# A change to a kernel

A Trainium2 kernel in raw Bass for eight cores. Each change is traced through the code before it is run; then its result is given, and at the end why.

## The inputs

From the reference program:

~~~python
kernel_name = 'mk_recurrent_d1_jaxref_4096_7d1c74'
def setup_inputs(seed: int = 0):
    np.random.seed(seed)
    _w = jnp.asarray
    def _L0_attn_setup():
        import jax, jax.numpy as jnp
        import numpy as np
        from jax import lax
        BLOCK_LEN = 128
        NEG_INF = -1000000000.0
        key = jax.random.key(seed)
        ks = jax.random.split(key, 8)
        N, L, Dm = (2, 8192, 4096)
        W, H, dh = (1024, 16, 64)
        s = lambda fan: 1.0 / np.sqrt(fan)
        return {'inputs': jax.random.normal(ks[0], (N, L, Dm), jnp.float32), 'conv_w': jax.random.normal(ks[1], (3, Dm, 3 * W), jnp.float32) * s(3 * Dm), 'conv_b': jnp.zeros((3 * W,), jnp.float32), 'wq': jax.random.normal(ks[2], (W, H, dh), jnp.float32) * s(W), 'bq': jnp.zeros((H, dh), jnp.float32), 'wk': jax.random.normal(ks[3], (W, H, dh), jnp.float32) * s(W), 'bk': jnp.zeros((H, dh), jnp.float32), 'wv': jax.random.normal(ks[4], (W, H, dh), jnp.float32) * s(W), 'bv': jnp.zeros((H, dh), jnp.float32), 'wo': jax.random.normal(ks[5], (H, dh, W), jnp.float32) * s(H * dh), 'bo': jnp.zeros((W,), jnp.float32), 'proj_w': jax.random.normal(ks[6], (W, Dm), jnp.float32) * s(W), 'proj_b': jnp.zeros((Dm,), jnp.float32)}
    _L0_attn_in = _L0_attn_setup()
    def _L0_ffn_setup():
        import jax, jax.numpy as jnp
        import numpy as np
        K_TOP = 8
        key = jax.random.key(seed)
        k1, k2, k3 = jax.random.split(key, 3)
        B, S, H, E = (4, 4096, 4096, 64)
        hidden_states = jax.random.normal(k1, (B, S, H), dtype=jnp.float32)
        router_weight = jax.random.normal(k2, (E, H), dtype=jnp.float32)
        router_bias = jnp.zeros((E,), dtype=jnp.float32)
        expert_bias = jax.random.normal(k3, (E, H), dtype=jnp.float32) * 0.1
        return {'hidden_states': hidden_states, 'router_weight': router_weight, 'router_bias': router_bias, 'expert_bias': expert_bias}
    _L0_ffn_in = _L0_ffn_setup()
    _d = {
        "L0_attn_inputs": _L0_attn_in["inputs"],
        "L0_attn_conv_w": _L0_attn_in["conv_w"],
        "L0_attn_conv_b": _L0_attn_in["conv_b"],
        "L0_attn_wq": _L0_attn_in["wq"],
        "L0_attn_bq": _L0_attn_in["bq"],
        "L0_attn_wk": _L0_attn_in["wk"],
        "L0_attn_bk": _L0_attn_in["bk"],
        "L0_attn_wv": _L0_attn_in["wv"],
        "L0_attn_bv": _L0_attn_in["bv"],
        "L0_attn_wo": _L0_attn_in["wo"],
        "L0_attn_bo": _L0_attn_in["bo"],
        "L0_attn_proj_w": _L0_attn_in["proj_w"],
        "L0_attn_proj_b": _L0_attn_in["proj_b"],
        "L0_ffn_router_weight": _L0_ffn_in["router_weight"],
        "L0_ffn_router_bias": _L0_ffn_in["router_bias"],
        "L0_ffn_expert_bias": _L0_ffn_in["expert_bias"],
    }
    _x0 = _d["L0_attn_inputs"]
    _d["L0_attn_inputs"] = jax.random.normal(jax.random.fold_in(jax.random.key(seed), 1), (2, 4096, 4096), dtype=_x0.dtype)
    del _x0
    return _d
~~~

## The kernel

This version passes the check below. Parts that the changes do not touch are left out, as marked.

~~~python
import contextlib
import numpy as np
import concourse.bass as bass
import concourse.mybir as mybir
from concourse.bass_utils import run_bass_kernel_spmd
F32 = mybir.dt.float32
BF16 = mybir.dt.bfloat16
AF = mybir.ActivationFunctionType
ALU = mybir.AluOpType
AX = mybir.AxisListType
D = 4096
NCH = 32
EPS = 1e-5
NF = 3
NU = 3
LOOK = 2
UNITS = 8
B_V = 0
B_F = 131072
B_U = B_F + NF * 6144
B_CV = B_U + NU * 4096
CVR = 8
B_KH = B_CV + CVR * 2048
B_TA = B_KH + 16384
B_TB = B_TA + 2048
B_PB = B_TB + 2048
B_PT = B_PB + 2048
B_QR = B_PT + 2048
AL_BYTES = B_QR + 2048
class Sem:
    def __init__(self, es, nc, name):
        self.h = es.enter_context(nc.semaphore(name))
        self.n = 0
class Eng:
    def __init__(self, sem):
        self.sem = sem
        self.ops = []
        self.got = {}
    def wait(self, *toks):
        for t in toks:
            if t is None:
                continue
            s, v = t
            if self.got.get(s.h.name, 0) >= v:
                continue
            self.got[s.h.name] = v
            self.ops.append(lambda e, s=s, v=v: e.wait_ge(s.h, v))
    def do(self, f, *toks, tok=False):
        self.wait(*toks)
        if not tok:
            self.ops.append(f)
            return None
        self.sem.n += 1
        self.ops.append(lambda e: f(e).then_inc(self.sem.h, 1))
        return (self.sem, self.sem.n)
    def dma(self, sem, out, in_, *toks):
        self.wait(*toks)
        sem.n += 16
        self.ops.append(lambda e: e.dma_start(out=out, in_=in_).then_inc(sem.h, 16))
        return (sem, sem.n)
    def run(self, e):
        for f in self.ops:
            f(e)
def build_program():
    nc = bass.Bass("TRN2", target_bir_lowering=False)
    def din(name, shape):
        return nc.dram_tensor(name, shape, F32, kind="ExternalInput").ap()
# ... lines 68 to 72 left out
    d_wv = din("wv", [1024, 1024])
    d_wo = din("wo", [1024, 1024])
    d_pw = din("pw", [1024, D])
    d_rw = din("rw", [128, 2048])
    d_eb = din("eb", [64, D])
# ... lines 78 to 83 left out
    d_rb = din("rbT", [128, 1])
    d_i128 = din("i128", [128, 128])
    d_mask4 = din("mask4", [128, 512])
    d_ones = din("ones2", [2, 128])
    d_out = nc.dram_tensor("out", [8, 128, D], F32, kind="ExternalOutput").ap()
    def dint(name, shape):
        return nc.dram_tensor(name, shape, BF16, kind="Internal").ap()
    d_qh = dint("qhs", [128, 8192])
    d_pt = dint("pts", [16, 128, 1024])
    d_wvb = dint("wvs", [1024, 1024])
    d_wob = dint("wos", [1024, 1024])
    d_pwb = dint("pws", [1024, D])
    d_ebb = dint("ebs", [64, D])
    d_pbs = nc.dram_tensor("pbs", [2, 32, 128], BF16, kind="Internal").ap()
    with contextlib.ExitStack() as es:
        def sb(name, shape, dt):
            return es.enter_context(nc.sbuf_tensor(name, shape, dt))
        t_i128 = sb("tI128", [128, 128], BF16)
        t_i128f = sb("tI128f", [128, 128], F32)
        t_mask4 = sb("tMask4", [128, 512], BF16)
        t_ones = sb("tOnes", [66, 128], BF16)
        t_pb = sb("tPb", [32, 128], F32)
        t_pbh = sb("tPbh", [32, 128], BF16)
        t_pbl = sb("tPbl", [32, 128], BF16)
# ... lines 108 to 111 left out
        t_boT = sb("tBoT", [128, 8], F32)
# ... lines 113 to 126 left out
        AL = sb("AL", [128, AL_BYTES // 2], BF16)
        PS = es.enter_context(nc.psum_tensor("PS", [128, 4096], F32))
        def bfv(off, cols, parts=128):
            return AL[0:parts, off // 2:off // 2 + cols]
        def f32v(off, cols, parts=128):
            return AL[0:parts, off // 2:off // 2 + 2 * cols].bitcast(F32)
        def bank(b, n=1):
            return PS[:, 512 * b:512 * (b + n)]
        xn = f32v(B_V, 8 * D).rearrange("p (j f) -> p j f", j=8)
        vreg = bfv(B_V, 65536).rearrange("p (j c f) -> p j c f", j=8, c=NCH)
        fsl = [f32v(B_F + 6144 * i, 1536).rearrange("p (t f) -> p t f", t=3) for i in range(NF)]
        fq = [f32v(B_F + 6144 * i, 1024) for i in range(NF)]
# ... lines 139 to 141 left out
        kh = bfv(B_KH, 8192).rearrange("p (c t) -> p c t", c=8)
# ... lines 143 to 145 left out
        rwT = f32v(B_CV, 2048).rearrange("p (c e) -> p c e", c=NCH)
# ... lines 147 to 154 left out
        ts8 = f32v(B_KH + 6464, 8)
        def vslice(c0, n):
            return [vreg[:, j, c0:c0 + n, :].rearrange("p c f -> p (c f)") for j in range(8)]
        wvb = vslice(0, 4)
        wob = vslice(4, 4)
        ptl = [vreg[:, n // 2, 8 + 4 * (n % 2):12 + 4 * (n % 2), :].rearrange("p c f -> p (c f)")
               for n in range(16)]
        vh = vslice(16, 4)
        pwx = vslice(20, 12)
        pwb = [[z[:, 1024 * i:1024 * i + 1024] for z in pwx] for i in range(3)] + [wvb]
        oT = [kh[:, c, :] for c in range(8)]
        ao = cvr
        pbf = bfv(B_PB, 1024)
        pts = bfv(B_PT, 1024)
        qr = [bfv(B_QR + 1024 * i, 512).rearrange("p (q t) -> p q t", q=4) for i in range(2)]
        ebv = bfv(B_U, D, 64)
        pbhl = AL[64:66, B_U // 2:B_U // 2 + D]
        xg = [f32v(B_F + 4096 * i, 1024) for i in range(4)]
        gw = [vreg[:, i, 8:16, :].rearrange("p c f -> p (c f)").bitcast(F32) for i in range(4)]
        sem = {}
        def S(name):
            if name not in sem:
                sem[name] = Sem(es, nc, name)
            return sem[name]
        PE, DV, AC, GP, SY = (Eng(S(n)) for n in ("cPE", "cDV", "cAC", "cGP", "cSY"))
        def mm(out, lhsT, rhs, start, stop, *toks, tok=False, skip=False):
            return PE.do(lambda e: e.matmul(out, lhsT, rhs, start=start, stop=stop,
                                            skip_group_check=skip), *toks, tok=tok)
        def tr(out, in_, ident, *toks, tok=False):
            return PE.do(lambda e: e.transpose(out, in_, ident), *toks, tok=tok)
        def tt(eng, out, a, b, op, *toks, tok=True):
            return eng.do(lambda e: e.tensor_tensor(out, a, b, op), *toks, tok=tok)
        def act(out, in_, func, *toks, bias=0.0, scale=1.0, accum=None, tok=True):
            if accum is None:
                return AC.do(lambda e: e.activation(out, in_, func, bias=bias, scale=scale),
                             *toks, tok=tok)
            return AC.do(lambda e: e.activation(out, in_, func, bias=bias, scale=scale,
                                                accum_out=accum), *toks, tok=tok)
        k_xe = SY.dma(S("sXE"), xe, d_xe)
        k_x = [[SY.dma(S(f"sX{j}{h}"), xn[:, j, 2048 * h:2048 * h + 2048],
                       d_x[j][:, 2048 * h:2048 * h + 2048]) for h in range(2)]
               for j in (0, 4, 1, 5, 2, 6, 3, 7)]
        k_x = [k_x[i] for i in (0, 2, 4, 6, 1, 3, 5, 7)]
        k_i128f = AC.dma(S("sC0"), t_i128f[:], d_i128)
        for t, d in ((t_cbT, d_cb), (t_bqT, d_bq), (t_bkT, d_bk),
                     (t_bvT, d_bv), (t_boT, d_bo), (t_rbT, d_rb), (t_pb, d_pb)):
            AC.dma(S("sC1"), t[:], d)
        AC.dma(S("sC1"), rwT.rearrange("p c e -> p (c e)"), d_rw)
        k_c1 = (S("sC1"), S("sC1").n)
        for t, d in ((t_i128[:], d_i128), (t_mask4[:], d_mask4), (t_ones[64:66, :], d_ones)):
            GP.dma(S("sC2"), t, d)
        k_c2 = (S("sC2"), S("sC2").n)
        k_eps = DV.do(lambda e: e.memset(t_eps[:], 4.0 * EPS), tok=True)
        def ln_stats(j, src, rows, loads, c0, c1):
            s0 = 48 * j
            k = None
            for c in range(c0, c1):
                k = DV.do(lambda e, c=c: e.bn_stats(stats[rows, s0 + 6 * c:s0 + 6 * c + 6],
                                                    src[rows, 512 * c:512 * c + 512]),
                          loads[c * len(loads) // 8], tok=(c == 7))
            return k
        def ln_var(j, rows, k):
            s0 = 48 * j
            k = DV.do(lambda e: e.bn_aggr(t_mv[rows, 2 * j:2 * j + 2], stats[rows, s0:s0 + 48]),
                      k, tok=True)
            return act(t_sd[rows, j:j + 1], t_mv[rows, 2 * j + 1:2 * j + 2], AF.Sqrt, k, k_eps,
                       bias=t_eps[rows, :], scale=4.0)
        def ln_coef(j, rows, k):
            k = DV.do(lambda e: e.reciprocal(t_rh[rows, j:j + 1], t_sd[rows, j:j + 1]), k, tok=True)
            return DV.do(lambda e: e.tensor_scalar(t_nmh[rows, j:j + 1], t_mv[rows, 2 * j:2 * j + 1],
                                                   t_rh[rows, j:j + 1], -1.0, ALU.mult, ALU.mult),
                         k, tok=True)
        def ln_apply(j, src, rows, k, n):
            w = D // n
            out = []
            for q in range(n):
                sl = src[rows, w * q:w * q + w]
                out.append(act(sl, sl, AF.Identity, k, bias=t_nmh[rows, j:j + 1],
                               scale=t_rh[rows, j:j + 1]))
            return out
# ... lines 235 to 241 left out
        all_r = slice(0, 128)
        k_xn = [None] * 8
        k_sd = None
# ... lines 245 to 250 left out
            k_sd = ln_var(j, all_r, ln_stats(j, xn[:, j, :], all_r, k_x[j], 2, 8))
            if i == 1:
                k_edge = act(t_edge[:], PS[:, 0:64], AF.Identity, k_ed)
        k_xn[7] = ln_apply(7, xn[:, 7, :], all_r, ln_coef(7, all_r, k_sd), 4)
        stream = []
        for p in range(24):
            for g in range(UNITS):
                if g == 2 and p in (8, 16):
                    stream += [("q" if p == 8 else "k", 0, i) for i in range(UNITS)]
                stream.append(("conv", p, g))
        f_free = [[k_ed] for _ in range(NF)]
        u_free = [None] * NU
        tb_free = [None]
        u_ready = [None] * len(stream)
        def prep(n):
            if n >= len(stream):
                return
            kind, p, g = stream[n]
            f, u = n % NF, n % NU
            if kind == "conv":
                k = SY.dma(S(f"sF{f}"), fsl[f].rearrange("p t f -> p (t f)"), d_cw[p, g], *f_free[f])
                us = usl[u].rearrange("p v c f -> p v (c f)")
                k1 = act(us[:, 0::3, :], fsl[f][:, 0::2, :], AF.Copy, k, u_free[u], scale=2.0)
                st = tb
                k2 = tt(DV, st, fsl[f][:, 0, :], fsl[f][:, 2, :], ALU.add, k, tb_free[0])
                tt(DV, us[:, 1, :], st, fsl[f][:, 1, :], ALU.add, k2, u_free[u], tok=False)
                k3 = tt(DV, us[:, 2, :], st, fsl[f][:, 1, :], ALU.subtract)
                f_free[f] = [k1, k3]
                tb_free[0] = k3
                u_ready[n] = [k1, k3]
            else:
                src = d_wq if kind == "q" else d_wk
                k = SY.dma(S(f"sF{f}"), fq[f], src[g], *f_free[f])
                k1 = DV.do(lambda e: e.tensor_copy(uq[u], fq[f]), k, u_free[u], tok=True)
                f_free[f] = [k1]
                u_ready[n] = [k1]
        drip = []
        def dripped(n):
            for _ in range(n):
                if drip:
                    drip.pop(0)()
# ... lines 292 to 296 left out
        k_eo = [None] * NCH
# ... lines 298 to 300 left out
        rd = {}
        u_next = 0
        def h2(a):
            return a.rearrange("p (h f) -> p h f", h=2)
        b_free = [None] * 4
        k_m = [None] * 4
        def conv0(n, cc):
            _, p, g = stream[n]
            u = n % NU
            c = 4 * g + cc
            PE.wait(*u_ready[n])
            PE.wait(*k_v[c])
            for v in (1, 2, 0, 3):
                k_m[v] = mm(h2(bank(v)), usl[u][:, v, cc, :], vreg[:, 2 * v:2 * v + 2, c, :],
                            c == 0, c == NCH - 1, tok=(cc == 3 and (v == 3 or g == UNITS - 1)))
            if cc == 3:
                u_free[u] = k_m[3]
        def conv_unit(n):
            _, p, g = stream[n]
            u = n % NU
            PE.wait(*u_ready[n])
            for v in (1, 2, 0, 3):
                if g == 0:
                    PE.wait(b_free[v])
                for cc in range(4):
                    k_m[v] = mm(h2(bank(v)), usl[u][:, v, cc, :],
                                vreg[:, 2 * v:2 * v + 2, 4 * g + cc, :],
                                g == 0 and cc == 0, g == UNITS - 1 and cc == 3,
                                tok=(cc == 3 and (v == 3 or g == UNITS - 1)))
            u_free[u] = k_m[3]
            return k_m[3]
        PE.wait(k_edge)
        for n in range(LOOK):
            prep(n)
        for st_ in range(NCH + 3):
            c = st_
            if c < NCH:
                i = c % 2
                for j in range(4):
                    k = tr(bE[:, 128 * j:128 * j + 128], xn[:, j, 128 * c:128 * c + 128],
# ... lines 341 to 354 left out
                def vout(v):
                    return vreg[:, 2 * v:2 * v + 2, c, :]
# ... lines 357 to 362 left out
            if 0 <= c < NCH:
                i = c % 2
                mm(p_lg[0:64, :], rwT[:, c, :], esb[i][:, 0:512], c == 0, c == NCH - 1,
                   k_eo[c][0], k_c1, skip=True)
                k_rt[c] = mm(p_lg[64:128, :], rwT[:, c, :], osb[i][:, 1:513], c == 0, c == NCH - 1,
                             k_eo[c][1], tok=True, skip=True)
                eo_free[i] = [*k_v[c], k_rt[c]]
# ... lines 370 to 378 left out
        k_pbs = SY.dma(S("sPB"), d_pbs[1], t_pbl[:])
# ... lines 380 to 383 left out
        def each(f, n, *toks):
            k = None
            for j in range(n):
                k = DV.do(lambda e, j=j: f(e, j), *toks, tok=(j == n - 1))
            return k
        def router_pe1(pb_):
            k = None
            for j in range(4):
                k = tr(pb_[:, 128 * j:128 * j + 128], lgT[:, 128 * j:128 * j + 128],
                       t_i128f[:], k_lgfree, tok=(j == 3))
            rd["k"] = DV.do(lambda e: e.tensor_copy(
                lgt.rearrange("p (e j f) -> p j e f", e=2, j=4),
                pb_.rearrange("p (j e f) -> p j e f", e=2, j=4)), k, tok=True)
            return rd["k"]
        def r_max():
            rd["k"] = DV.do(lambda e: e.reduce_max(nm8, lgt3, axis=AX.X, negate=True), rd["k"], tok=True)
        def r_sub():
            rd["k"] = each(lambda e, j: e.tensor_scalar(lgt3[:, j, :], lgt3[:, j, :],
                                                        nm8[:, j:j + 1], None, ALU.add), 8, rd["k"])
        def r_exp():
            rd["k"] = act(lgt, lgt, AF.Exp, rd["k"])
        def r_top():
            rd["k"] = each(lambda e, j: e.max(t8a3[:, j, :], lgt3[:, j, :]), 8, rd["k"])
        def r_sum():
            DV.do(lambda e: e.reduce_sum(ts8, t8a3, axis=AX.X), rd["k"])
            k = DV.do(lambda e: e.reduce_sum(rs8, lgt3, axis=AX.X), tok=True)
            rd["k"] = DV.do(lambda e: e.reciprocal(rs8, rs8), k, tok=True)
# ... lines 411 to 420 left out
        def r_norm():
            rd["k"] = each(lambda e, j: e.tensor_scalar(lgt3[:, j, :], lgt3[:, j, :],
                                                        rs8[:, j:j + 1], None, ALU.mult), 8, rd["k"])
# ... lines 424 to 435 left out
        def b8(z):
            return z.rearrange("p (b t) -> p b t", b=8)
        def eo(z, e):
            return z.rearrange("p (b e t) -> p b e t", b=8, e=2)[:, :, e, :]
        def evac(p):
            i = p % CVR
            ka = act(ta, bank(1), AF.Identity, k_m[1], cv_tok.get(p - 1), bias=t_cbT[:, p:p + 1])
            kb = tt(DV, tb, bank(2), ta, ALU.add, k_m[2], ka, tb_free[0])
            kd = tt(DV, ta, ta, bank(2), ALU.subtract)
            k0 = tt(DV, eo(cvr[i], 0), b8(bank(0)), b8(tb), ALU.add, k_m[0], kb, cv_free[i])
            k3 = tt(DV, eo(cvr[i], 1), b8(ta), b8(bank(3)), ALU.subtract, k_m[3], kd)
            b_free[:] = [k0, ka, kd, k3]
            cv_tok[p] = k3
            tb_free[0] = k0
        def proj_unit(n, kind, g, cv0):
            u = n % NU
            pr = 4 + 2 * (g % 2)
            PE.wait(*u_ready[n])
            PE.wait(pj_free[g % 2])
            k = None
            for kc in range(8):
                for h in range(2):
                    k = mm(bank(pr + h), uq[u][:, 128 * kc:128 * kc + 128],
                           cvr[(cv0 + kc) % CVR][:, 512 * h:512 * h + 512],
                           kc == 0, kc == 7, cv_tok[cv0 + kc], tok=(kc == 7 and h == 1))
            u_free[u] = k
            bias, sc = (t_bqT, 0.125) if kind == "q" else (t_bkT, 1.0)
            for h in range(2):
                ke = act(kh[:, g, 512 * h:512 * h + 512], bank(pr + h), AF.Identity, k, kh_free[0],
                         k_bq, bias=bias[:, g:g + 1], scale=sc)
            pj_free[g % 2] = ke
            for kc in range(8):
                cv_free[(cv0 + kc) % CVR] = k
            return ke
# ... lines 470 to 472 left out
        def blk2(a, b):
            return a[:, 128 * b:128 * b + 128]
        bS = [bank(4), bank(5)]
        bS2 = bank(4, 2)
        bT = bank(6).bitcast(BF16)
        NHB = 16
        a = [dict() for _ in range(NHB)]
        s_at = [1 + 37 * n // 10 for n in range(NHB)]
        at = {}
        kq_ld = [None] * (NHB + 2)
        def q_load(n):
            if n < NHB:
                b, h = divmod(n, 2)
                src = d_qh.rearrange("p (c t) -> p c t", c=8)[:, 4 * h:4 * h + 4,
                                                              128 * b:128 * b + 128]
                kq_ld[n] = GP.dma(S(f"sQR{n % 2}"), qr[n % 2], src, k_qsp,
                                  a[n - 2]["s1"] if n >= 2 else None)
        def at_s(n):
            b, h = divmod(n, 2)
            if n == 0:
                PE.wait(k_kh, k_c2)
            else:
                PE.wait(a[n - 1]["nrm"])
            PE.wait(kq_ld[n])
            for par in range(2):
                mm(bS[par], t_i128[:], t_mask4[:], True, False)
            for q in range(4):
                for par in range(2):
                    rows = slice(64 * par, 64 * par + 64)
                    a[n][f"s{par}"] = mm(bS[par][:, 128 * q:128 * q + 128], qr[n % 2][rows, q, :],
                                         blk2(kh[:, 4 * h + q, :], b)[rows], False, q == 3,
                                         tok=(q == 3))
            q_load(n + 2)
        def at_max(n):
            for par in range(2):
                o = 16 * (n % 2) + 4 * par
                a[n][f"max{par}"] = DV.do(lambda e, par=par, o=o: e.reduce_max(
                    t_nm[:, o:o + 4], bS[par].rearrange("p (q t) -> p q t", q=4),
                    axis=AX.X, negate=True), a[n][f"s{par}"], tok=True)
        def at_exp(n, par):
            for q in range(4):
                o = 16 * (n % 2) + 4 * par + q
                z = bS[par][:, 128 * q:128 * q + 128]
                a[n]["exp"] = act(z, z, AF.Exp, a[n][f"max{par}"], bias=t_nm[:, o:o + 1],
                                  accum=t_rs[:, o:o + 1], tok=(q == 3))
        def at_nrm(n):
            o = 16 * (n % 2)
            k = DV.do(lambda e: e.reciprocal(t_rr[:, o:o + 8], t_rs[:, o:o + 8]), a[n]["exp"], tok=True)
            if n >= 1:
                DV.wait(a[n - 1]["t"])
            a[n]["nrm"] = tt(DV, pbf.rearrange("p (q t) -> p q t", q=8),
                             bS2.rearrange("p (q t) -> p q t", q=8),
                             t_rr[:, o:o + 8].unsqueeze(2).to_broadcast([128, 8, 128]), ALU.mult, k)
        def at_t(n):
            PE.wait(a[n]["nrm"])
            if n >= 1:
                PE.wait(a[n - 1]["pts"])
            for z in range(8):
                a[n]["t"] = tr(bT[:, 128 * z:128 * z + 128], pbf[:, 128 * z:128 * z + 128],
                               t_i128[:], tok=(z == 7))
        def at_pts(n):
            if n >= 1:
                AC.wait(a[n - 1]["sp"])
            a[n]["pts"] = act(pts, bT, AF.Copy, a[n]["t"])
            a[n]["sp"] = GP.dma(S("sPS"), d_pt[n], pts, a[n]["pts"])
        def side_pe(slot):
            for n in range(NHB):
                if s_at[n] + 3 == slot:
                    at_t(n)
            for n in range(NHB):
                if s_at[n] == slot:
                    at_s(n)
        def side_rest(slot):
            for n in range(NHB):
                if s_at[n] + 3 == slot:
                    at_pts(n)
                if s_at[n] + 1 == slot:
                    at_exp(n, 1)
                    at_nrm(n)
                if s_at[n] == slot:
                    at_max(n)
                    at_exp(n, 0)
        def cast_w(p):
            w = (k_unit[-1],)
            if p == 1:
                for kc in range(8):
                    r = slice(128 * kc, 128 * kc + 128)
                    rd["wv"] = GP.dma(S("sWV"), d_wvb[r, :], d_wv[r, :], *w)
            elif p == 2:
                for kc in range(8):
                    r = slice(128 * kc, 128 * kc + 128)
                    rd["wo"] = GP.dma(S("sWO"), d_wob[r, :], d_wo[r, :], *w)
                rd["eb"] = GP.dma(S("sEB"), d_ebb, d_eb)
            elif 3 <= p < 11:
                r = slice(128 * (p - 3), 128 * (p - 3) + 128)
                rd["pw"] = GP.dma(S("sPW"), d_pwb[r, :], d_pw[r, :], *w)
        evac(0)
        k_unit = [k_m[3]]
        k_unit23 = []
        slot = None
        PE.wait(k_lgfree)
        for n in range(UNITS, len(stream)):
            kind, p, g = stream[n]
            prep(n + LOOK)
            if kind == "conv":
                if g == 0:
                    cast_w(p)
                if g == 1:
                    if p == 1:
                        router_pe1(bank(5))
# ... lines 583 to 585 left out
                dripped(1)
                if slot is not None:
                    side_pe(slot)
                k_unit.append(conv_unit(n))
                if p == 23:
                    k_unit23.append(k_unit[-1])
                if slot is not None:
                    side_rest(slot)
                    slot += 1
                if g == UNITS - 1:
                    evac(p)
            else:
                if g == 0:
                    kh_free[0] = rd["wm"] if kind == "q" else k_qsp
                    pj_free = [rd["wm"], rd["wm"]]
                k_kh = proj_unit(n, kind, g, 0 if kind == "q" else 8)
                if g == UNITS - 1:
                    if kind == "q":
                        k_qsp = SY.dma(S("sQS"), d_qh, kh.rearrange("p c t -> p (c t)"), k_kh)
                        q_load(0)
                        q_load(1)
                    else:
                        slot = 0
        for kc in range(8):
            k_wv = GP.dma(S("sWVL"), wvb[kc], d_wvb[128 * kc:128 * kc + 128, :], k_unit23[0], rd["wv"])
        k_pt = [SY.dma(S(f"sPT{n}"), ptl[n], d_pt[n], k_unit23[3], a[n]["sp"]) for n in range(NHB)]
        for kc in range(8):
            k_wo = SY.dma(S("sWOL"), wob[kc], d_wob[128 * kc:128 * kc + 128, :], k_unit23[1], rd["wo"])
        k_eb = SY.dma(S("sEBL"), ebv, d_ebb, k_unit23[7], rd["eb"])
        for i in range(2):
            k_pb = SY.dma(S("sPB2"), pbhl[i:i + 1, :],
                          d_pbs[i].rearrange("(o a) b -> o (a b)", o=1), k_pbs)
        def load_pw(i, *toks):
            for kc in range(8):
                k = SY.dma(S(f"sPWL{i}"), pwb[i][kc],
                           d_pwb[128 * kc:128 * kc + 128, 1024 * i:1024 * i + 1024], *toks, rd["pw"])
            return k
        PE.wait(a[NHB - 1]["nrm"], a[NHB - 1]["pts"], k_wv)
        vfree = [(), ()]
        k_vh = []
        def values(b):
            pr = 4 + 2 * (b % 2)
            PE.wait(*vfree[b % 2])
            for h in range(2):
                for kc in range(8):
                    k = mm(bank(pr + h), blk2(cvr[kc], b), wvb[kc][:, 512 * h:512 * h + 512],
                           kc == 0, kc == 7, cv_tok[16 + kc], tok=(kc == 7))
                if h == 0:
                    ke0 = act(vh[b][:, 0:512], bank(pr), AF.Copy, k)
                else:
                    ke1 = DV.do(lambda e: e.tensor_copy(vh[b][:, 512:1024], bank(pr + 1)), k, tok=True)
            vfree[b % 2] = (ke0, ke1)
            k_vh.append((ke0, ke1))
            return k
        def at_pv(n):
            b, h = divmod(n, 2)
            dst = bank(n % 2)
            PE.wait(k_pt[n], k_vh[b][h])
            PE.wait(*(b_free if n < 2 else [a[n - 2]["o"]]))
            for q in range(4):
                for par in range(2):
                    hd = 2 * (4 * h + q) + par
                    z = 512 * par + 128 * q
                    k = mm(dst[64 * par:64 * par + 64, 128 * q:128 * q + 128],
                           vh[b][:, 64 * hd:64 * hd + 64], ptl[n][:, z:z + 128],
                           True, True, tok=(q == 3 and par == 1), skip=True)
            a[n]["pv"] = k
            bias = t_bvT[:, 4 * h:4 * h + 4].unsqueeze(2).to_broadcast([128, 4, 128])
            a[n]["o"] = tt(DV, kh[:, 4 * h:4 * h + 4, 128 * b:128 * b + 128],
                           dst.rearrange("p (j t) -> p j t", j=4), bias, ALU.add, k,
                           a[NHB - 1]["s0"], a[NHB - 1]["s1"])
        k_ao = {}
        w_free = [None, None]
        def wo_group(G):
            PE.wait(a[8 * G + 7]["o"], k_wo)
            for c in range(8):
                dst = bank(2 + c % 2)
                PE.wait(w_free[c % 2])
                for kc in range(8):
                    k = mm(dst, wob[kc][:, 128 * c:128 * c + 128], oT[kc][:, 512 * G:512 * G + 512],
                           kc == 0, kc == 7, tok=(kc == 7))
                out = ao[c].rearrange("p (e k t) -> p k e t", e=2, k=8)[:, 4 * G:4 * G + 4]
                src = dst.rearrange("p (k e t) -> p k e t", k=4, e=2)
                if c % 2 == 0:
                    w_free[0] = act(out, src, AF.Identity, k, k_vpe, bias=t_boT[:, c:c + 1])
                else:
                    w_free[1] = DV.do(lambda e, out=out, src=src, c=c: e.tensor_scalar(
                        out, src, t_boT[:, c:c + 1], None, ALU.add), k, k_vpe, tok=True)
            k_ao[G] = (w_free[0], w_free[1])
        for b in range(8):
            k_vpe = values(b)
            if b:
                at_pv(2 * b - 2)
                at_pv(2 * b - 1)
        wo_group(0)
        at_pv(14)
        at_pv(15)
        wo_group(1)
        last = a[NHB - 1]
        NM = 32
        NX = 4
        def piece(m):
            i, r = divmod(m, 8)
            return r // 2 + 4 * (r % 2), i
# ... lines 690 to 692 left out
        s_tok = [None] * NM
        m_tok = [None] * NM
        o_tok = [None] * NM
        w_tok = [None] * NM
        def load(m):
            if m < NM:
                t, i = piece(m)
                w = (o_tok[m - NX],) if m >= NX else f_free[0] + f_free[1] + f_free[2]
                x_tok[m] = SY.dma(S(f"sXG{m % NX}"), xg[m % NX],
                                  d_x[t][:, 1024 * i:1024 * i + 1024], *w)
        def finish(m):
            t, ci = piece(m)
            i = m % 4
            m_tok[m] = tt(DV, gw[i], bank(4 * (m % 2), 2), gw[i], ALU.mult, g_tok[m], s_tok[m])
            o_tok[m] = tt(GP, gw[i], gw[i], xg[i], ALU.add, m_tok[m], x_tok[m])
            load(m + NX)
            w_tok[m] = SY.dma(S(f"sOUT{i}"), d_out[t][:, 1024 * ci:1024 * ci + 1024], gw[i], o_tok[m])
        k_pwl = [load_pw(0, k_unit23[7])]
        for m in range(NX):
            load(m)
        k_pwl += [load_pw(1), load_pw(2), load_pw(3, k_vpe)]
        PE.wait(last["o"], a[NHB - 2]["o"], *vfree[0], *vfree[1], k_eb, k_pb)
        DV.wait(last["pv"], rd["sc"])
        for m in range(NM):
            t, ci = piece(m)
            i = m % 4
            sb0 = 4 * (m % 2)
            if m >= 2:
                PE.wait(z_tok[m - 2], m_tok[m - 2])
            PE.wait(*k_ao[0], *k_ao[1], k_pwl[ci])
            for h in range(2):
                c0 = 1024 * ci + 512 * h
                kg = mm(bank(sb0 + 2 + h), t_wmT[:, 128 * t:128 * t + 128], ebv[:, c0:c0 + 512],
                        True, True, tok=(h == 1))
            for h in range(2):
                c0 = 1024 * ci + 512 * h
                for kc in range(8):
                    mm(bank(sb0 + h), ao[kc][:, 128 * t:128 * t + 128],
                       pwb[ci][kc][:, 512 * h:512 * h + 512], kc == 0, False)
                s_tok[m] = mm(bank(sb0 + h), t_ones[64:66, :], pbhl[:, c0:c0 + 512], False, True,
                              tok=(h == 1))
            z_tok[m] = DV.do(lambda e, i=i, t=t, sb0=sb0: e.scalar_tensor_tensor(
                gw[i], xg[i], t_sc[:, t:t + 1], bank(sb0 + 2, 2), ALU.mult, ALU.add),
                x_tok[m], kg, w_tok[m - 4] if m >= 4 else None, tok=True)
            g_tok[m] = act(gw[i], gw[i], AF.Silu, z_tok[m], bias=t_scb[:, t:t + 1])
            if m >= 1:
                finish(m - 1)
        finish(NM - 1)
        SY.wait(*w_tok[NM - 4:])
        with nc.Block() as blk:
            blk.sync(SY.run)
# ... lines 744 to 748 left out
def _prep(inputs):
    f32 = np.float32
    def arr(name):
        return np.asarray(inputs[name], f32)
    def cont(z):
        return np.ascontiguousarray(z)
# ... lines 755 to 757 left out
    def heads(name):
        return cont(arr(name).reshape(8, 128, 8, 128).transpose(2, 1, 0, 3).reshape(8, 128, 1024))
    pos = np.concatenate([2 * np.arange(64), 2 * np.arange(64) + 1])
    m1 = np.where(pos[None, :] <= pos[:, None], f32(0.0), f32(-1e9)).astype(f32)
    common = dict(
        cw=cw, wq=heads("L0_attn_wq"), wk=heads("L0_attn_wk"),
        wv=cont(arr("L0_attn_wv").reshape(1024, 1024)),
        wo=cont(arr("L0_attn_wo").reshape(1024, 1024)),
        pw=cont(arr("L0_attn_proj_w")),
        rw=cont(arr("L0_ffn_router_weight").reshape(64, 32, 128).transpose(2, 1, 0).reshape(128, 2048)),
        eb=cont(arr("L0_ffn_expert_bias")),
# ... lines 769 to 774 left out
        rbT=cont(np.tile(arr("L0_ffn_router_bias").reshape(64, 1), (2, 1))),
        i128=np.eye(128, dtype=f32),
        mask4=cont(np.concatenate([m1] * 4, axis=1)),
        ones2=np.ones((2, 128), f32),
    )
    zrow = np.zeros((1, D), f32)
    maps = []
# ... lines 782 to 802 left out
~~~

## The check

Each version is built for the chip and then run in the instruction-level simulator with its race detector on. The run must end, and the outputs must be finite and agree with the reference within bounds. A version can fail by a data race, a semaphore race, a deadlock, NaN or inf, wrong values, a read of memory that it has not written, or a refusal by the build. The simulator fills memory that was never written with NaN and refuses most reads of bytes that still belong to an earlier tile.

## Change 1, to the kernel above

~~~diff
--- before.py
+++ after.py
@@ -84,16 +84,12 @@
     d_rb = din("rbT", [128, 1])
     d_i128 = din("i128", [128, 128])
     d_mask4 = din("mask4", [128, 512])
-    d_ones = din("ones2", [2, 128])
+    d_ones = din("ones2", [64, 128])
     d_out = nc.dram_tensor("out", [8, 128, D], F32, kind="ExternalOutput").ap()
     def dint(name, shape):
         return nc.dram_tensor(name, shape, BF16, kind="Internal").ap()
     d_qh = dint("qhs", [128, 8192])
     d_pt = dint("pts", [16, 128, 1024])
-    d_wvb = dint("wvs", [1024, 1024])
-    d_wob = dint("wos", [1024, 1024])
-    d_pwb = dint("pws", [1024, D])
-    d_ebb = dint("ebs", [64, D])
     d_pbs = nc.dram_tensor("pbs", [2, 32, 128], BF16, kind="Internal").ap()
     with contextlib.ExitStack() as es:
         def sb(name, shape, dt):
@@ -101,7 +97,7 @@
         t_i128 = sb("tI128", [128, 128], BF16)
         t_i128f = sb("tI128f", [128, 128], F32)
         t_mask4 = sb("tMask4", [128, 512], BF16)
-        t_ones = sb("tOnes", [66, 128], BF16)
+        t_ones = sb("tOnes", [128, 128], BF16)
         t_pb = sb("tPb", [32, 128], F32)
         t_pbh = sb("tPbh", [32, 128], BF16)
         t_pbl = sb("tPbl", [32, 128], BF16)
@@ -155,21 +151,22 @@
         ts8 = f32v(B_KH + 6464, 8)
         def vslice(c0, n):
             return [vreg[:, j, c0:c0 + n, :].rearrange("p c f -> p (c f)") for j in range(8)]
-        wvb = vslice(0, 4)
+        wvb = [kh[:, c, :] for c in range(8)]
+        oT = vslice(0, 4)
         wob = vslice(4, 4)
         ptl = [vreg[:, n // 2, 8 + 4 * (n % 2):12 + 4 * (n % 2), :].rearrange("p c f -> p (c f)")
                for n in range(16)]
         vh = vslice(16, 4)
         pwx = vslice(20, 12)
         pwb = [[z[:, 1024 * i:1024 * i + 1024] for z in pwx] for i in range(3)] + [wvb]
-        oT = [kh[:, c, :] for c in range(8)]
         ao = cvr
         pbf = bfv(B_PB, 1024)
         pts = bfv(B_PT, 1024)
         qr = [bfv(B_QR + 1024 * i, 512).rearrange("p (q t) -> p q t", q=4) for i in range(2)]
         ebv = bfv(B_U, D, 64)
-        pbhl = AL[64:66, B_U // 2:B_U // 2 + D]
-        xg = [f32v(B_F + 4096 * i, 1024) for i in range(4)]
+        pbhl = AL[64:128, B_U // 2:B_U // 2 + D]
+        stg = [f32v(B_F + 4096 * i, 1024) for i in range(4)]
+        xg = [vreg[:, 4 + i, 8:16, :].rearrange("p c f -> p (c f)").bitcast(F32) for i in range(4)]
         gw = [vreg[:, i, 8:16, :].rearrange("p c f -> p (c f)").bitcast(F32) for i in range(4)]
         sem = {}
         def S(name):
@@ -195,13 +192,13 @@
                        d_x[j][:, 2048 * h:2048 * h + 2048]) for h in range(2)]
                for j in (0, 4, 1, 5, 2, 6, 3, 7)]
         k_x = [k_x[i] for i in (0, 2, 4, 6, 1, 3, 5, 7)]
+        k_rw = SY.dma(S("sRW"), rwT.rearrange("p c e -> p (c e)"), d_rw)
         k_i128f = AC.dma(S("sC0"), t_i128f[:], d_i128)
         for t, d in ((t_cbT, d_cb), (t_bqT, d_bq), (t_bkT, d_bk),
                      (t_bvT, d_bv), (t_boT, d_bo), (t_rbT, d_rb), (t_pb, d_pb)):
             AC.dma(S("sC1"), t[:], d)
-        AC.dma(S("sC1"), rwT.rearrange("p c e -> p (c e)"), d_rw)
         k_c1 = (S("sC1"), S("sC1").n)
-        for t, d in ((t_i128[:], d_i128), (t_mask4[:], d_mask4), (t_ones[64:66, :], d_ones)):
+        for t, d in ((t_i128[:], d_i128), (t_mask4[:], d_mask4), (t_ones[64:128, :], d_ones)):
             GP.dma(S("sC2"), t, d)
         k_c2 = (S("sC2"), S("sC2").n)
         k_eps = DV.do(lambda e: e.memset(t_eps[:], 4.0 * EPS), tok=True)
@@ -224,10 +221,10 @@
             return DV.do(lambda e: e.tensor_scalar(t_nmh[rows, j:j + 1], t_mv[rows, 2 * j:2 * j + 1],
                                                    t_rh[rows, j:j + 1], -1.0, ALU.mult, ALU.mult),
                          k, tok=True)
-        def ln_apply(j, src, rows, k, n):
+        def ln_apply(j, src, rows, k, n, qs=None):
             w = D // n
             out = []
-            for q in range(n):
+            for q in range(n) if qs is None else qs:
                 sl = src[rows, w * q:w * q + w]
                 out.append(act(sl, sl, AF.Identity, k, bias=t_nmh[rows, j:j + 1],
                                scale=t_rh[rows, j:j + 1]))
@@ -251,13 +248,25 @@
             k_sd = ln_var(j, all_r, ln_stats(j, xn[:, j, :], all_r, k_x[j], 2, 8))
             if i == 1:
                 k_edge = act(t_edge[:], PS[:, 0:64], AF.Identity, k_ed)
-        k_xn[7] = ln_apply(7, xn[:, 7, :], all_r, ln_coef(7, all_r, k_sd), 4)
+        k_co7 = ln_coef(7, all_r, k_sd)
+        k_xn[7] = ln_apply(7, xn[:, 7, :], all_r, k_co7, 4, [0])
+        W_AT = {30: 0, 34: 1, 38: 2, 42: 3, 53: 4, 55: 5, 57: 6, 59: 7}
         stream = []
+        ui = []
+        nu = 0
+        slot = -1000
         for p in range(24):
             for g in range(UNITS):
                 if g == 2 and p in (8, 16):
                     stream += [("q" if p == 8 else "k", 0, i) for i in range(UNITS)]
+                    slot = 0 if p == 16 else slot
+                if slot in W_AT:
+                    stream.append(("w", 0, W_AT[slot]))
                 stream.append(("conv", p, g))
+                slot += 1
+        for kind, _, _ in stream:
+            ui.append(nu % NU)
+            nu += kind != "w"
         f_free = [[k_ed] for _ in range(NF)]
         u_free = [None] * NU
         tb_free = [None]
@@ -266,7 +275,7 @@
             if n >= len(stream):
                 return
             kind, p, g = stream[n]
-            f, u = n % NF, n % NU
+            f, u = n % NF, ui[n]
             if kind == "conv":
                 k = SY.dma(S(f"sF{f}"), fsl[f].rearrange("p t f -> p (t f)"), d_cw[p, g], *f_free[f])
                 us = usl[u].rearrange("p v c f -> p v (c f)")
@@ -278,6 +287,11 @@
                 f_free[f] = [k1, k3]
                 tb_free[0] = k3
                 u_ready[n] = [k1, k3]
+            elif kind == "w":
+                k = SY.dma(S(f"sF{f}"), fq[f], d_wv[128 * g:128 * g + 128, :], *f_free[f])
+                rd["wv"] = GP.do(lambda e: e.tensor_copy(wvb[g], fq[f]), k, a[7 if g < 4 else 15]["s0"],
+                                 a[7 if g < 4 else 15]["s1"], tok=True)
+                f_free[f] = [rd["wv"]]
             else:
                 src = d_wq if kind == "q" else d_wk
                 k = SY.dma(S(f"sF{f}"), fq[f], src[g], *f_free[f])
@@ -306,7 +320,7 @@
         k_m = [None] * 4
         def conv0(n, cc):
             _, p, g = stream[n]
-            u = n % NU
+            u = ui[n]
             c = 4 * g + cc
             PE.wait(*u_ready[n])
             PE.wait(*k_v[c])
@@ -317,7 +331,7 @@
                 u_free[u] = k_m[3]
         def conv_unit(n):
             _, p, g = stream[n]
-            u = n % NU
+            u = ui[n]
             PE.wait(*u_ready[n])
             for v in (1, 2, 0, 3):
                 if g == 0:
@@ -330,10 +344,12 @@
             u_free[u] = k_m[3]
             return k_m[3]
         PE.wait(k_edge)
-        for n in range(LOOK):
-            prep(n)
         for st_ in range(NCH + 3):
             c = st_
+            if c in (1, 2):
+                prep(c - 1)
+            if c in (3, 4, 5):
+                k_xn[7] += ln_apply(7, xn[:, 7, :], all_r, k_co7, 4, [c - 2])
             if c < NCH:
                 i = c % 2
                 for j in range(4):
@@ -363,7 +379,7 @@
             if 0 <= c < NCH:
                 i = c % 2
                 mm(p_lg[0:64, :], rwT[:, c, :], esb[i][:, 0:512], c == 0, c == NCH - 1,
-                   k_eo[c][0], k_c1, skip=True)
+                   k_eo[c][0], k_rw, skip=True)
                 k_rt[c] = mm(p_lg[64:128, :], rwT[:, c, :], osb[i][:, 1:513], c == 0, c == NCH - 1,
                              k_eo[c][1], tok=True, skip=True)
                 eo_free[i] = [*k_v[c], k_rt[c]]
@@ -448,7 +464,7 @@
             cv_tok[p] = k3
             tb_free[0] = k0
         def proj_unit(n, kind, g, cv0):
-            u = n % NU
+            u = ui[n]
             pr = 4 + 2 * (g % 2)
             PE.wait(*u_ready[n])
             PE.wait(pj_free[g % 2])
@@ -477,18 +493,18 @@
         bT = bank(6).bitcast(BF16)
         NHB = 16
         a = [dict() for _ in range(NHB)]
-        s_at = [1 + 37 * n // 10 for n in range(NHB)]
+        s_at = [1 + 33 * n // 10 for n in range(NHB)]
         at = {}
         kq_ld = [None] * (NHB + 2)
         def q_load(n):
             if n < NHB:
-                b, h = divmod(n, 2)
+                h, b = divmod(n, 8)
                 src = d_qh.rearrange("p (c t) -> p c t", c=8)[:, 4 * h:4 * h + 4,
                                                               128 * b:128 * b + 128]
                 kq_ld[n] = GP.dma(S(f"sQR{n % 2}"), qr[n % 2], src, k_qsp,
                                   a[n - 2]["s1"] if n >= 2 else None)
         def at_s(n):
-            b, h = divmod(n, 2)
+            h, b = divmod(n, 8)
             if n == 0:
                 PE.wait(k_kh, k_c2)
             else:
@@ -552,22 +568,7 @@
                 if s_at[n] == slot:
                     at_max(n)
                     at_exp(n, 0)
-        def cast_w(p):
-            w = (k_unit[-1],)
-            if p == 1:
-                for kc in range(8):
-                    r = slice(128 * kc, 128 * kc + 128)
-                    rd["wv"] = GP.dma(S("sWV"), d_wvb[r, :], d_wv[r, :], *w)
-            elif p == 2:
-                for kc in range(8):
-                    r = slice(128 * kc, 128 * kc + 128)
-                    rd["wo"] = GP.dma(S("sWO"), d_wob[r, :], d_wo[r, :], *w)
-                rd["eb"] = GP.dma(S("sEB"), d_ebb, d_eb)
-            elif 3 <= p < 11:
-                r = slice(128 * (p - 3), 128 * (p - 3) + 128)
-                rd["pw"] = GP.dma(S("sPW"), d_pwb[r, :], d_pw[r, :], *w)
         evac(0)
-        k_unit = [k_m[3]]
         k_unit23 = []
         slot = None
         PE.wait(k_lgfree)
@@ -575,8 +576,6 @@
             kind, p, g = stream[n]
             prep(n + LOOK)
             if kind == "conv":
-                if g == 0:
-                    cast_w(p)
                 if g == 1:
                     if p == 1:
                         router_pe1(bank(5))
@@ -586,41 +585,52 @@
                 dripped(1)
                 if slot is not None:
                     side_pe(slot)
-                k_unit.append(conv_unit(n))
+                k = conv_unit(n)
                 if p == 23:
-                    k_unit23.append(k_unit[-1])
+                    k_unit23.append(k)
                 if slot is not None:
                     side_rest(slot)
                     slot += 1
                 if g == UNITS - 1:
                     evac(p)
-            else:
+            elif kind != "w":
                 if g == 0:
                     kh_free[0] = rd["wm"] if kind == "q" else k_qsp
                     pj_free = [rd["wm"], rd["wm"]]
                 k_kh = proj_unit(n, kind, g, 0 if kind == "q" else 8)
                 if g == UNITS - 1:
                     if kind == "q":
-                        k_qsp = SY.dma(S("sQS"), d_qh, kh.rearrange("p c t -> p (c t)"), k_kh)
+                        k_qsp = GP.dma(S("sQS"), d_qh, kh.rearrange("p c t -> p (c t)"), k_kh)
                         q_load(0)
                         q_load(1)
                     else:
                         slot = 0
+        k_pt = [SY.dma(S(f"sPT{n}"), ptl[n], d_pt[n], k_unit23[3], a[n]["sp"]) for n in range(NHB)]
+        st_n = [0]
+        st_free = [f_free[0] + f_free[1] + f_free[2]] * 4
+        def staged(eng, dst, src, *toks):
+            i = st_n[0] % 4
+            st_n[0] += 1
+            rows = slice(0, dst.shape[0])
+            k = SY.dma(S(f"sST{i}"), stg[i][rows, :], src, *st_free[i])
+            if eng is AC:
+                k = act(dst, stg[i][rows, :], AF.Copy, k, *toks)
+            else:
+                k = eng.do(lambda e: e.tensor_copy(dst, stg[i][rows, :]), k, *toks, tok=True)
+            st_free[i] = [k]
+            return k
+        def stage_pw(eng, i, kc, *toks):
+            return staged(eng, pwb[i][kc], d_pw[128 * kc:128 * kc + 128, 1024 * i:1024 * i + 1024], *toks)
         for kc in range(8):
-            k_wv = GP.dma(S("sWVL"), wvb[kc], d_wvb[128 * kc:128 * kc + 128, :], k_unit23[0], rd["wv"])
-        k_pt = [SY.dma(S(f"sPT{n}"), ptl[n], d_pt[n], k_unit23[3], a[n]["sp"]) for n in range(NHB)]
+            k_wo = staged(GP, wob[kc], d_wo[128 * kc:128 * kc + 128, :], k_unit23[1])
+        k_z = DV.do(lambda e: e.memset(pbhl, 0.0), k_unit23[7], tok=True)
+        k_pwl = [None] * 4
         for kc in range(8):
-            k_wo = SY.dma(S("sWOL"), wob[kc], d_wob[128 * kc:128 * kc + 128, :], k_unit23[1], rd["wo"])
-        k_eb = SY.dma(S("sEBL"), ebv, d_ebb, k_unit23[7], rd["eb"])
+            k_pwl[0] = stage_pw(GP, 0, kc, k_unit23[7])
         for i in range(2):
             k_pb = SY.dma(S("sPB2"), pbhl[i:i + 1, :],
-                          d_pbs[i].rearrange("(o a) b -> o (a b)", o=1), k_pbs)
-        def load_pw(i, *toks):
-            for kc in range(8):
-                k = SY.dma(S(f"sPWL{i}"), pwb[i][kc],
-                           d_pwb[128 * kc:128 * kc + 128, 1024 * i:1024 * i + 1024], *toks, rd["pw"])
-            return k
-        PE.wait(a[NHB - 1]["nrm"], a[NHB - 1]["pts"], k_wv)
+                          d_pbs[i].rearrange("(o a) b -> o (a b)", o=1), k_pbs, k_z)
+        PE.wait(a[NHB - 1]["nrm"], a[NHB - 1]["pts"], rd["wv"])
         vfree = [(), ()]
         k_vh = []
         def values(b):
@@ -638,10 +648,10 @@
             k_vh.append((ke0, ke1))
             return k
         def at_pv(n):
-            b, h = divmod(n, 2)
-            dst = bank(n % 2)
+            h, b = divmod(n, 8)
+            dst = bank(h)
             PE.wait(k_pt[n], k_vh[b][h])
-            PE.wait(*(b_free if n < 2 else [a[n - 2]["o"]]))
+            PE.wait(*(b_free if b == 0 else [a[n - 1]["o"]]))
             for q in range(4):
                 for par in range(2):
                     hd = 2 * (4 * h + q) + par
@@ -651,13 +661,13 @@
                            True, True, tok=(q == 3 and par == 1), skip=True)
             a[n]["pv"] = k
             bias = t_bvT[:, 4 * h:4 * h + 4].unsqueeze(2).to_broadcast([128, 4, 128])
-            a[n]["o"] = tt(DV, kh[:, 4 * h:4 * h + 4, 128 * b:128 * b + 128],
-                           dst.rearrange("p (j t) -> p j t", j=4), bias, ALU.add, k,
-                           a[NHB - 1]["s0"], a[NHB - 1]["s1"])
+            out = vreg[:, 4 * h:4 * h + 4, 0:4, :].rearrange("p j c f -> p j (c f)")
+            a[n]["o"] = tt(DV, out[:, :, 128 * b:128 * b + 128], dst.rearrange("p (j t) -> p j t", j=4),
+                           bias, ALU.add, k, k_unit23[7])
         k_ao = {}
         w_free = [None, None]
         def wo_group(G):
-            PE.wait(a[8 * G + 7]["o"], k_wo)
+            PE.wait(a[4 * G + 3]["o"], a[4 * G + 11]["o"], k_wo)
             for c in range(8):
                 dst = bank(2 + c % 2)
                 PE.wait(w_free[c % 2])
@@ -666,19 +676,22 @@
                            kc == 0, kc == 7, tok=(kc == 7))
                 out = ao[c].rearrange("p (e k t) -> p k e t", e=2, k=8)[:, 4 * G:4 * G + 4]
                 src = dst.rearrange("p (k e t) -> p k e t", k=4, e=2)
-                if c % 2 == 0:
-                    w_free[0] = act(out, src, AF.Identity, k, k_vpe, bias=t_boT[:, c:c + 1])
-                else:
-                    w_free[1] = DV.do(lambda e, out=out, src=src, c=c: e.tensor_scalar(
-                        out, src, t_boT[:, c:c + 1], None, ALU.add), k, k_vpe, tok=True)
+                w_free[c % 2] = DV.do(lambda e, out=out, src=src, c=c: e.tensor_scalar(
+                    out, src, t_boT[:, c:c + 1], None, ALU.add), k, k_vpe, tok=True)
             k_ao[G] = (w_free[0], w_free[1])
         for b in range(8):
             k_vpe = values(b)
             if b:
-                at_pv(2 * b - 2)
-                at_pv(2 * b - 1)
+                at_pv(b - 1)
+                at_pv(b + 7)
+        for i in range(4):
+            k_eb = staged(AC, ebv[:, 1024 * i:1024 * i + 1024], d_eb[:, 1024 * i:1024 * i + 1024])
+        for kc in range(8):
+            k_pwl[1] = stage_pw(AC, 1, kc, k_unit23[7])
+        for kc in range(8):
+            k_pwl[2] = stage_pw(AC, 2, kc)
         wo_group(0)
-        at_pv(14)
+        at_pv(7)
         at_pv(15)
         wo_group(1)
         last = a[NHB - 1]
@@ -697,7 +710,7 @@
         def load(m):
             if m < NM:
                 t, i = piece(m)
-                w = (o_tok[m - NX],) if m >= NX else f_free[0] + f_free[1] + f_free[2]
+                w = (o_tok[m - NX],) if m >= NX else (last["pv"],)
                 x_tok[m] = SY.dma(S(f"sXG{m % NX}"), xg[m % NX],
                                   d_x[t][:, 1024 * i:1024 * i + 1024], *w)
         def finish(m):
@@ -707,11 +720,9 @@
             o_tok[m] = tt(GP, gw[i], gw[i], xg[i], ALU.add, m_tok[m], x_tok[m])
             load(m + NX)
             w_tok[m] = SY.dma(S(f"sOUT{i}"), d_out[t][:, 1024 * ci:1024 * ci + 1024], gw[i], o_tok[m])
-        k_pwl = [load_pw(0, k_unit23[7])]
         for m in range(NX):
             load(m)
-        k_pwl += [load_pw(1), load_pw(2), load_pw(3, k_vpe)]
-        PE.wait(last["o"], a[NHB - 2]["o"], *vfree[0], *vfree[1], k_eb, k_pb)
+        PE.wait(last["o"], a[7]["o"], *vfree[0], *vfree[1], k_eb, k_pb)
         DV.wait(last["pv"], rd["sc"])
         for m in range(NM):
             t, ci = piece(m)
@@ -724,17 +735,18 @@
                 c0 = 1024 * ci + 512 * h
                 kg = mm(bank(sb0 + 2 + h), t_wmT[:, 128 * t:128 * t + 128], ebv[:, c0:c0 + 512],
                         True, True, tok=(h == 1))
+                mm(bank(sb0 + h), t_ones[64:128, :], pbhl[:, c0:c0 + 512], True, False)
             for h in range(2):
-                c0 = 1024 * ci + 512 * h
                 for kc in range(8):
-                    mm(bank(sb0 + h), ao[kc][:, 128 * t:128 * t + 128],
-                       pwb[ci][kc][:, 512 * h:512 * h + 512], kc == 0, False)
-                s_tok[m] = mm(bank(sb0 + h), t_ones[64:66, :], pbhl[:, c0:c0 + 512], False, True,
-                              tok=(h == 1))
+                    s_tok[m] = mm(bank(sb0 + h), ao[kc][:, 128 * t:128 * t + 128],
+                                  pwb[ci][kc][:, 512 * h:512 * h + 512], False, kc == 7,
+                                  tok=(h == 1 and kc == 7))
             z_tok[m] = DV.do(lambda e, i=i, t=t, sb0=sb0: e.scalar_tensor_tensor(
                 gw[i], xg[i], t_sc[:, t:t + 1], bank(sb0 + 2, 2), ALU.mult, ALU.add),
                 x_tok[m], kg, w_tok[m - 4] if m >= 4 else None, tok=True)
             g_tok[m] = act(gw[i], gw[i], AF.Silu, z_tok[m], bias=t_scb[:, t:t + 1])
+            if m < 8:
+                k_pwl[3] = stage_pw(AC, 3, m, k_vpe)
             if m >= 1:
                 finish(m - 1)
         finish(NM - 1)
@@ -775,7 +787,7 @@
         rbT=cont(np.tile(arr("L0_ffn_router_bias").reshape(64, 1), (2, 1))),
         i128=np.eye(128, dtype=f32),
         mask4=cont(np.concatenate([m1] * 4, axis=1)),
-        ones2=np.ones((2, 128), f32),
+        ones2=cont(np.repeat((np.arange(64) < 2).astype(f32)[:, None], 128, axis=1)),
     )
     zrow = np.zeros((1, D), f32)
     maps = []
~~~

### Trace

1. Hunks in order.
- `d_ones` becomes [64,128], and DRAM scratch `wvs/wos/pws/ebs` goes. `t_ones` grows to 128 partitions.
- `wvb` moves to `kh` and `oT` to `vslice(0, 4)`. `pbhl` covers partitions 64..127. New `stg` lies on B_F, and `xg` moves into `vreg[:, 4+i, 8:16]`.
- `rwT` is loaded by SY on `sRW`. `k_c1` no longer covers it.
- `ln_apply` of row block 7 is split. `stream` gains eight "w" entries, and `ui` replaces `n % NU`.
- `prep` gains a "w" branch with a GP copy. The first two preps move into the `st_` loop, and the router matmul waits on `k_rw`.
- `s_at` is denser, and n maps to (h, b) instead of (b, h). `cast_w` goes, and `k_qsp` moves to GP.
- `staged` replaces the bf16 reloads. `at_pv`, `wo_group`, the loads and the final loop change accordingly. The bias matmul goes first with K=64.

2. Slot arithmetic for "w". The builder sets `slot = 0` at p=16, g=2, and the main loop sets it to 0 after the last "k" unit, so both give conv (16,2) slot 0. The remaining slots are 0..61. `s_at[7] = 1 + 231//10 = 24` and `s_at[15] = 1 + 495//10 = 50`. Entry w0 sits before conv slot 30 and is prepared two entries earlier, at slot 28, so `a[7]["s0"]` exists. Entry w4 sits before slot 53 and is prepared at slot 51, before that slot's side work, and `a[15]` was filled at slot 50. Entry w7 at slot 59 is inside the stream. No KeyError arises.

3. May the GP copy overwrite live K data? `h, b = divmod(n, 8)`, so n=0..7 read `kh` chunks 0..3 and n=8..15 read chunks 4..7. The copy for g<4 waits `a[7]["s0"]` and `a[7]["s1"]`, and the others wait `a[15]`. Both tokens are on the q==3 matmuls, and the Trainium skill (TensorE: Matmul & The Clock Gate) states that matmuls complete in program order. Those waits close it.

4. Slot rings. `f = n % NF` is used by every entry, "w" included, and each waits `*f_free[f]`, so `sF{f}` is never incremented by two DMAs in flight. `ui` counts only non-"w" entries. When unit n+2 is prepared, the previous user of its u slot is three non-"w" entries back, at most n-1, so its `u_free[u]` is already set. For three entries w, conv, conv the previous user is older still. Closed by `u_free[u] = k_m[3]`.

5. Start of the kernel. `prep(0)` runs at st_=1 and `prep(1)` at st_=2. The conv0 call lines are left out; the loop's `NCH + 3` trips fit a pipeline offset, and only a call at st_=0 would miss `u_ready[0]`. Quarter q of block 7 is applied at st_=3,4,5 for q=1,2,3, and transposes need q=1 only at chunk 8. The token index line is left out; with list lengths 1,2,3,4 at c=0,3,4,5, both `c//8` and `c*len//32` give 0 up to c=7 and 1 at c=8. `vreg[:, j, c]` lies exactly on 512-byte chunk c of `xn[:, j]`, so chunks 8..31 are still x when scaled.

6. The removed `k_c1` wait on PE. The router matmul waited for all of sC1, which also covered `t_cbT`. Now it waits `k_rw`. Does `evac(0)` still see `t_cbT` ordered? Its line `act(ta, bank(1), ..., k_m[1], ..., bias=t_cbT[:, p:p + 1])` names no `k_c1`. Formerly PE's wait carried it. The lines between the loop and `evac(0)` that read `t_rbT`, `t_pb` and make `k_bq` are left out in part. Those must obtain `k_c1` by some wait, and one on AC, or on a chain into AC, would close this. The printed lines neither close it nor show the gap is real. It remains a risk.

7. Attention at the new spacing. Gaps are 3 or 4 slots. With gap 3, slot s+3 runs `at_t(n)` and then `at_s(n+1)`. The latter waits `a[n]["nrm"]`, emitted at s+1. `at_t(n)` waits `a[n-1]["pts"]`, emitted by s_at[n-1]+3 ≤ s_at[n]. `at_nrm(n)` waits `a[n-1]["t"]`, also already emitted. The last `at_t` is at slot 53. Banks 4, 5 and 6 keep their guards.

8. Values and PV. PE waits `rd["wv"]`, the last GP copy. `at_pv(n)` uses `bank(h)` and waits `a[n-1]["o"]`, the previous reader of the same bank; for b=0 it waits all of `b_free`. `vh[b]` columns for h=0 end at 511 (`ke0`), and h=1 uses 512 up (`ke1`). Emission pairs b-1 and b+7, then 7 and 15, covering all sixteen. `oT` goes to `vreg[:, 4h:4h+4, 0:4]` after `k_unit23[7]`. `wo_group(G)` reads b=4G..4G+3 for both h, and waits n=4G+3 and n=4G+11. G=0 gives 3 and 11, G=1 gives 7 and 15: correct.

9. Staging. Four `stg` slots take 16384 bytes of B_F's 18432. The first use waits all three `f_free` lists, and later uses wait the consumer, so `sST{i}` has one DMA at a time. `wob` is c 4..7 and waits `k_unit23[1]`. `pwb[0]` is c 20..31 and waits `k_unit23[7]`. `ebv` names no PE token, but AC had already waited the values token, which is later than `k_unit23[7]`. `pwb[3]` overwrites `kh` after `k_vpe`, at m=0..7, and is first read at m=24 through `k_pwl[ci]`. For m=8, `k_pwl[1]` is already set.

10. `pbhl`. The DVE memset of partitions 64..127 waits `k_unit23[7]`. The two row DMAs wait `k_z`, and PE waits `k_pb` for both. `ones2` is 1 in rows 0 and 1 and 0 in the other 62, so the sum is pb high plus low. Start partition 64 with K=64 is a legal row position.

11. Final loop. Each bank opens with the ones matmul (`True, False`), then eight `False` ones, stop at kc==7. One group is open per bank, so no `first_mm` clears another. Neighbouring `ebv` and ones matmuls use different row halves and different banks (sb0+2+h against sb0+h), as the Trainium skill (PSUM — Partial Sum Buffer) requires for row tiles. Banks 0 and 1 are freed by `a[7]["o"]` and `last["o"]`, banks 2 and 3 by `k_ao`, and banks 4..7 by `vfree`.

12. `xg[i]` lies on `ptl[8+2i]` and `ptl[9+2i]`, and `gw[i]` on `ptl[2i]` and `ptl[2i+1]`. The loads wait `last["pv"]`, the last PV matmul in PE order, and DV waits it too. Reloads wait `o_tok[m-4]`, which follows `z_tok` through `m_tok`.

13. Deadlock. Every token waited on is created earlier in emission order, on SY, GP and AC alike, so that order is a valid schedule. GP copies have SBUF operands only, and fp32-to-bf16 casts by DMA remain on GP.

14. The forecast is a pass. The riskiest new access in the printed code is the GP write of `wvb[g]` into live `kh`, closed by the `a[7]`/`a[15]` waits. The remaining doubt is step 6, which would be a data race on `t_cbT` or its companions if no left-out line waits for `k_c1`.

Verdict before the run: it passes the check (chance of passing: 73 in 100).

### Result

The version passed the check. It also gave the right result on a Trainium2 chip.

## Why change 1 passed

A near version failed with a data race:

~~~text
RaceCondition: Serialization hazard (Pool instruction with Q7 core 4 writing SBUF partitions 64-79 then Pool instruction with Q7 core 0 writing SBUF partitions 64-79): the earlier instruction is Pool instruction #152 and engine Pool is only synchronized with Pool instructions through #148 when the current instruction issues; two Q7 cores both reading, or both writing, the same 16 SBUF partitions at the same time can corrupt data and hang the Pool engine (seen on trn2 hardware). Make the Pool engine wait for the earlier instruction's completion before it issues the current one.
Earlier instruction:
[cut]
~~~

From that version to this one:

~~~diff
--- before.py
+++ after.py
@@ -624,10 +624,8 @@
         for kc in range(8):
             k_wo = staged(GP, wob[kc], d_wo[128 * kc:128 * kc + 128, :], k_unit23[1])
-        k_z = GP.do(lambda e: e.memset(pbhl, 0.0), k_unit23[7], tok=True)
+        k_z = DV.do(lambda e: e.memset(pbhl, 0.0), k_unit23[7], tok=True)
         k_pwl = [None] * 4
         for kc in range(8):
             k_pwl[0] = stage_pw(GP, 0, kc, k_unit23[7])
-        for i in range(4):
-            k_eb = staged(GP, ebv[:, 1024 * i:1024 * i + 1024], d_eb[:, 1024 * i:1024 * i + 1024])
         for i in range(2):
             k_pb = SY.dma(S("sPB2"), pbhl[i:i + 1, :],
@@ -687,4 +685,6 @@
                 at_pv(b - 1)
                 at_pv(b + 7)
+        for i in range(4):
+            k_eb = staged(AC, ebv[:, 1024 * i:1024 * i + 1024], d_eb[:, 1024 * i:1024 * i + 1024])
         for kc in range(8):
             k_pwl[1] = stage_pw(AC, 1, kc, k_unit23[7])
~~~

The change could most easily have broken at the clearing of `pbhl`, which is `AL[64:128, ...]`. The passing line is `k_z = DV.do(lambda e: e.memset(pbhl, 0.0), ...)`. The near version issued that memset on `GP`, between the `wob` copies and the `pwb[0]` copies.

The deciding rule is in the message: two Q7 cores may not write the same 16 partitions at once. Cores count from the operand's start partition, so a memset starting at 64 puts core 0 on partitions 64-79. A 128-partition `tensor_copy` starting at 0 puts core 4 there. The bytes differ (`B_U` against `vreg`), so no ordinary data wait orders the two.

The `staged` ring leaves exactly this gap. The copy for kc=7 waits a DMA that waited `st_free` from kc=3, four copies earlier. The message's #152, with Pool synchronized only through #148, fits that distance. The likely pair is therefore the last `wob` copy and the memset. The wait on `k_unit23[7]` is a PE token and does not order Pool after itself.

With the memset on the Vector engine, the printed Pool compute instructions all start at partition 0, so each core keeps its own partitions. The later DMAs into `pbhl` wait `k_z`.

The trace in hindsight. The pass rests on steps 3, 8, 9, 11 and 12, whose waits hold when recounted, and on step 10, which gives the memset to the Vector engine. One detail of step 9 is false: `pwb[0]` is c 20..23, because each `pwb[i]` for i in 0..2 takes 1024 of the 3072 columns of c 20..31. The wait on `k_unit23[7]` covers either extent, so its conclusion stands.

Steps 10 and 13 do not ask which Q7 cores serve which partitions, so the reason for that engine choice was not reached. Step 6 rested on left-out lines: the pass settles that the checker found no unordered read of `t_cbT`. Step 5 rested on a left-out call position and token index. The pass shows both hold in the simulator, and the chip result was right.

To carry over. When a change adds Pool compute instructions or moves one to Pool, compare the operands' start partitions with those of neighbouring Pool instructions.
